# A change to a kernel

A Trainium2 kernel in raw Bass. Each change is traced through the code before it is run; then its result is given, and at the end why.

## The inputs

From the reference program:

~~~python
kernel_name = 'mk_adaln_attn_ffn_d2_seqx_r8_71c9fd'
~~~

The reference program's inputs, by name, type and shape:

~~~text
x: float32 [64, 32, 512]
itok_B_78_3631: int32 [64]
itok_B_0_4: int32 [64]
itok_B_6_15: int32 [64]
itok_B_0_7: int32 [64]
L0_cond_log_dt: float32 [32]
L0_cond_C: float32 [32, 64, 2]
L0_cond_log_A_real: float32 [32, 64]
L0_cond_A_imag: float32 [32, 64]
L0_cond_D: float32 [32]
L0_attn_wq: float32 [512, 6144]
L0_attn_wkv: float32 [512, 8256]
L0_attn_wo: float32 [4096, 512]
L0_cond2_weight: float32 [512, 512]
L0_cond2_bias: float32 [512]
L0_cond2_lora_A: float32 [5, 512, 32]
L0_cond2_lora_B: float32 [512, 32]
L0_ffn_w_gate: float32 [8, 170, 64]
L0_ffn_w_up: float32 [8, 170, 64]
L0_ffn_w_down: float32 [8, 64, 170]
L1_cond_base_weight: float32 [512, 512]
L1_cond_base_bias: float32 [512]
L1_cond_lora_A_w: float32 [32, 16, 512]
L1_cond_lora_B_w: float32 [32, 512, 16]
L1_attn_bv_q: float32 [4, 128]
L1_attn_bv_k: float32 [4, 128]
L1_attn_bv_v: float32 [4, 128]
L1_cond2_W: float32 [512, 512]
L1_cond2_Wr: float32 [8, 512]
L1_cond2_A: float32 [8, 16, 512]
L1_cond2_B: float32 [8, 512, 16]
L1_ffn_W_base: float32 [512, 512]
L1_ffn_b_base: float32 [512]
L1_ffn_W_router: float32 [8, 512]
L1_ffn_b_router: float32 [8]
L1_ffn_lora_A: float32 [8, 512, 16]
L1_ffn_lora_B: float32 [8, 16, 512]
~~~

## The kernel

This version passes the check below. Parts that the changes do not touch are left out, as marked.

~~~python
from contextlib import ExitStack
import numpy as np
import concourse.bass as bass
from concourse import mybir
F32 = mybir.dt.float32
F32R = mybir.dt.float32r
I32 = mybir.dt.int32
U32 = mybir.dt.uint32
ACT = mybir.ActivationFunctionType
ALU = mybir.AluOpType
AX_X = mybir.AxisListType.X
P = 128
BATCH, SEQ, DIM = 64, 32, 512
TOK = BATCH * SEQ
KC = DIM // P
# ... lines 16 to 19 left out
HEADS, DH, DQ = 32, 128, 192
GH = 2
# ... lines 22 to 26 left out
LI, LJ = 16, 32
# ... lines 28 to 40 left out
NE, ER = 8, 16
# ... lines 42 to 61 left out
def constant_table():
# ... lines 63 to 76 left out
    fields = {
# ... lines 78 to 83 left out
        "ident": np.eye(P),
# ... lines 85 to 88 left out
        "iota": np.broadcast_to(np.arange(NE), (P, NE)),
        "count": np.broadcast_to(1 + np.arange(NE), (P, NE)),
        "per_count": np.broadcast_to(1.0 / (1 + np.arange(NE)), (P, NE)),
        "sign_up": sign_up.reshape(P, -1),
        "sign_down": sign_down.reshape(P, -1),
    }
    at, n = {}, 0
    for name, a in fields.items():
# ... lines 97 to 113 stand in the diff
    ctx = ExitStack()
    with ctx:
        def sb(stack, name, shape, dt=F32):
            return stack.enter_context(nc.sbuf_tensor(name, shape, dt))
        def sem(stack, name):
            return stack.enter_context(nc.semaphore(name))
        def overlaid(stack, name, shape):
            with nc.sbuf_tensor(f"{name}_f32", shape, F32) as plain:
                pass
            return plain, sb(stack, name, shape, F32R)
        resid = sb(ctx, "resid", [P, KC, TOK])
        consts = sb(ctx, "consts", [P, t["consts"].shape[1]])
        psum = ctx.enter_context(nc.psum_tensor("psum", [P, 8, TT], F32))
        kernel_rows = nc.dram_tensor("kernel_rows", [SEQ, RROW], F32, kind="Internal").ap()
        t["l1_comp"] = nc.dram_tensor("l1_comp", [P, CROWS * CW], F32, kind="Internal").ap()
        def const(name):
            a, b = CONST[name]
            return consts[:, a:b]
# ... lines 132 to 135 left out
        later = {
            "ffn": sb(ctx, "ffn_small", [P, 24]),
            "l1": sb(ctx, "l1_small", [P, 64]),
            "label_mask": sb(ctx, "label_mask", [P, 2, BATCH]),
            "rows": sb(ctx, "gather_rows", [P, BATCH // ABATCH], U32),
            "lang": sb(ctx, "lang", [P, TOK // P, NE]),
            "rows_now": sb(ctx, "rows_now", [P, AGROUPS], U32),
# ... lines 143 to 149 stand in the diff
        s4d_and_convolution(nc, t, sb, sem, const, consts, resid, psum, kernel_rows, later, hw, v_tok)
        attention(nc, t, sb, sem, overlaid, const, mm3, resid, psum, kept_raw, kept, hw, v_tok)
        attn.close()
        later["ranks_raw"], later["ranks"] = overlaid(ctx, "ranks", [P, 4, TT])
        octonion_ffn(nc, t, sb, sem, overlaid, const, mm3, resid, psum, kept_raw, kept, later)
        layer_one(nc, t, sb, sem, const, mm3, resid, psum, kept_raw, kept, later)
# ... lines 156 to 186 left out
def s4d_and_convolution(nc, t, sb, sem, const, consts, resid, psum, kernel_rows, later, hw, v_tok):
    ctx = ExitStack()
    with ctx:
# ... lines 190 to 196 stand in the diff
        dt, ar = prm[:, 0, :], prm[:, 1, :]
        ai, cr, ci = prm[:, 2, :], prm[:, 3, :], prm[:, 4, :]
# ... lines 199 to 201 left out
        lensi = sb(ctx, "lensi", [P, BATCH], I32)
        lens = sb(ctx, "lens", [P, BATCH])
        mask = sb(ctx, "mask", [P, KC, BATCH])
        theta = sb(ctx, "theta", [P, SEQ, NW])
        turns = sb(ctx, "turns", [P, SEQ, NW])
        mag = sb(ctx, "mag", [P, SEQ, LI + LJ])
        left = sb(ctx, "left", [P, SEQ, LI])
        right = sb(ctx, "right", [P, SEQ, LJ])
# ... lines 210 to 216 stand in the diff
        mask_ready = sem(ctx, "mask_ready")
        trig_ready, trig_done = sem(ctx, "trig_ready"), sem(ctx, "trig_done")
        mag_ready, mag_done = sem(ctx, "mag_ready"), sem(ctx, "mag_done")
# ... lines 220 to 226 stand in the diff
        HALFB = BATCH // 2
        y0 = v_tok[:].rearrange("p h t s n -> p (h t s n)").rearrange("p (c b s) -> p c b s", c=KC, s=SEQ)
        u_all = resid[:].rearrange("p c (b s) -> p c b s", s=SEQ)
        overlapping = bass.AP(tensor=kernel_rows.tensor, offset=0, ap=[[RROW, SEQ], [1, P], [1, DIM]])
        base = theta[:].rearrange("p h n -> p (h n)")[:, 0:3 * OCT * OH * OD // P].rearrange("p (w n) -> p w n", w=3)
        ids_i = sb(ctx, "ids_i", [P, ID_COLS], I32)
        ids = sb(ctx, "ids", [P, ID_COLS])
# ... lines 234 to 269 stand in the diff
            sp.dma_start(l1[:, 0:32], t["l1_small"]).then_inc(later_in, 16)
            sp.dma_start(l1[:, 56:64], t["router_bias"]).then_inc(later_in, 16)
            sp.dma_start(ids_i[:], t["ids"]).then_inc(later_in, 16)
            def store_rows(q):
                sp.wait_ge(rows_ready, q + 1)
                sp.dma_start(kernel_rows[q * NB:(q + 1) * NB, 0:DIM].rearrange("h (i j) -> i h j", i=LI),
                             rows[:, q * NB * LJ:(q + 1) * NB * LJ].rearrange("i (h j) -> i h j", h=NB)
                             ).then_inc(rows_stored, 16)
            def load_hankel(h, b):
                src = overlapping[bass.ds(h, 1), :, :].rearrange("h p n -> (h p) n")
                sp.dma_start(hankel[:, b, :], src).then_inc(hankel_in[b], 16)
            def load_quarter(q):
                sp.wait_ge(rows_stored, 16 * (q + 2))
                for b in range(NB):
                    if q > 0:
# ... lines 285 to 304 stand in the diff
        def _(dve):
            then, tt, ts, stt = chained(dve, step)
            def per_lag(a, n):
                return a.unsqueeze(2).broadcast_to([P, a.shape[1], n])
            def per_position(a, n=NB):
# ... lines 310 to 326 left out
            dve.wait_ge(const_in, 16)
# ... lines 328 to 384 left out
            def mask_turn(q, k):
                dve.wait_ge(conv_done, q * NCB + (k + 1))
                at = slice(q * NB + k * PB, q * NB + (k + 1) * PB)
                y = psum[:, k, :].rearrange("p (s c b) -> p s c b", s=PB, c=KC)
                for half, (dst, sem_done) in enumerate(((y0[:, :, :, at], y_first),
# ... lines 390 to 423 left out
            for k in range(2):
                ts(later["label_mask"][:, k, :], ids[:, 0:BATCH], const("labeler")[:, k:k + 1], 0.5, ALU.is_equal, ALU.mult)
            rows_f = ids[:, BATCH:BATCH + BATCH // ABATCH]
            ts(rows_f, rows_f, 0.0, ADA - 1.0, ALU.max, ALU.min)
            ts(rows_f, rows_f, float(AR), const("adapter_rank"), ALU.mult, ALU.add)
            then(dve.tensor_copy(later["rows"][:], rows_f))
            lang = later["lang"][:]
            tt(lang, ids[:, BATCH + BATCH // ABATCH:].unsqueeze(2).broadcast_to([P, TOK // P, NE]),
               const("iota").unsqueeze(1).broadcast_to([P, TOK // P, NE]), ALU.is_equal)
            ts(lang, lang, 5.0, None, ALU.mult)
            for k in range(NCB - 1):
                mask_turn(QUARTERS - 1, k)
# ... lines 436 to 439 left out
            stt(l1[:, 32:44], psum[:, 4, 4:16], 1.0 / P, l1[:, 44:56], ALU.mult, ALU.mult)
# ... lines 441 to 449 stand in the diff
            act.activation(mag[:], mag[:], ACT.Exp).then_inc(mag_done, 1)
            def sines(q):
# ... lines 452 to 469 stand in the diff
            then, tt, ts, _ = chained(pool, pool_step)
# ... lines 471 to 477 left out
            pool.wait_ge(const_in, 16)
            pool.wait_ge(params_in, 32)
            then(pool.tensor_copy(lens[:], lensi[:]))
            for c in range(KC):
                pool.tensor_scalar(mask[:, c, :], lens[:], const("feature")[:, c:c + 1], None, ALU.is_gt).then_inc(mask_ready, 1)
# ... lines 483 to 485 left out
        @block.tensor
        def _(pe):
            def kernels(q):
                pe.wait_ge(factors_ready, q + 1)
                for h in range(NB):
                    mm = pe.matmul(kernel_bank(q)[:, h * LJ:(h + 1) * LJ], left[:, q * NB + h, :],
                                   right[:, q * NB + h, :], start=True, stop=True)
                mm.then_inc(kernels_done, 1)
            def convolve(q, k):
# ... lines 495 to 537 stand in the diff
            convolve(QUARTERS - 1, NCB - 1)
PROD = {"P1": 0, "P6": 1, "P5": 2, "P2": 3, "P7": 4, "P4": 5, "P3": 6}
# ... lines 540 to 542 left out
VCOLS = 2 * GH * DH
# ... lines 544 to 552 left out
class HeadWeights:
    def __init__(self, stack, sb, sem, overlaid, kept_raw, kept):
        self.wh_raw, self.wh = overlaid(stack, "wh", [P, 8, 2, 2 * DH])
        self.raw = sb(stack, "raw", [P, 3, KC * 2 * DH])
        self.kept_raw, self.kept = kept_raw, kept
        self.raw_in = [sem(stack, f"raw_in{i}") for i in range(3)]
# ... lines 559 to 565 left out
    def blocks(self, kind):
# ... lines 567 to 570 left out
    def part(self, kind, j, low, plain=False):
        if kind == "V":
            at = j * 2 * VCOLS + low * VCOLS
# ... lines 574 to 578 left out
    def high(self, act, it, kind, js, fresh=False):
        w = self.order(it, kind)
        a11, a12, a21, a22 = self.blocks(kind)
        for j in js:
            if j == 0:
                for p, n in self.landed(it, kind):
                    act.wait_ge(self.raw_in[p], n)
            if not fresh and (kind != "V" or j == 0):
                act.wait_ge(self.prod_done, product_count(self.last_user(it, kind), 6 if kind == "V" else min(j, 5)))
            src = {0: a11, 3: a12, 5: a22}[j] if j in (0, 3, 5) else self.part(kind, j, 1, True)
            if j in SUM_OF:
                act.wait_ge(self.sum_done, w * 4 + (SUM_OF[j] + 1))
            act.activation(self.part(kind, j, 0), src, ACT.Copy).then_inc(self.hi_done, 1)
    def sums(self, pool, it, kind, ks, fresh=False):
# ... lines 593 to 595 left out
        for k in ks:
            if k == 0:
                for p, n in self.landed(it, kind):
                    pool.wait_ge(self.raw_in[p], n)
# ... lines 600 to 612 left out
    def low(self, pool, it, kind, js):
        w = self.order(it, kind)
        a11, a12, a21, a22 = self.blocks(kind)
        for j in js:
            src = {0: a11, 3: a12, 5: a22}[j] if j in (0, 3, 5) else self.part(kind, j, 1, True)
# ... lines 618 to 630 left out
    def load_head(self, sp, t, it, q, k):
        kind = f"H{k}"
        (p, _), = self.landed(0, kind)
        before = {"H0": it * 35, "H1": it * 35 + 7, "H2": it * 35 + 28, "H3": it * 35 + 35}[kind]
        wait_apart(sp, self.lo_done, before + 7, self.passed)
        src = t["attn_w"][bass.ds(q * 2 + k // 2, 1), :, 0:2 * KC * GH * DH].rearrange(
            "g p (k a n) -> (g p) k a n", k=2 * KC, a=GH)[:, :, k % 2, :]
        sp.dma_start(self.raw[:, p, :].rearrange("p (k n) -> p k n", k=2 * KC), src).then_inc(self.raw_in[p], 16)
    def load_values(self, sp, t, it, q):
        for half, p in ((0, 2), (1, 0)):
            wait_apart(sp, self.lo_done, it * 35 + (21 + 7 * half), self.passed)
            sp.dma_start(self.raw[:, p, :], t["attn_w"][bass.ds(q * 2 + half, 1), :, VOFF:VOFF + KC * GH * DH]
                         .rearrange("g p n -> (g p) n")).then_inc(self.raw_in[p], 16)
def attention(nc, t, sb, sem, overlaid, const, mm3, resid, psum, kept_raw, kept, hw, v_tok):
    QUADS, HALFTOK = HEADS // 4, 2 * TT
    ctx = ExitStack()
    with ctx:
# ... lines 648 to 674 left out
        block = ctx.enter_context(nc.Block())
# ... lines 676 to 696 left out
        def _(sp):
# ... lines 698 to 701 left out
            def body(it, pair, first=False, turn=False, turned=False, last=False):
                q = it - pair * QUADS
                hw.load_values(sp, t, it, q)
                if turned:
                    sp.wait_ge(y_ready, 14)
                    for c in range(KC):
                        sp.dma_start(resid[:, c, HALFTOK:], t["xT"][c * P:(c + 1) * P, HALFTOK:]).then_inc(x1_in, 16)
# ... lines 709 to 711 left out
                if last:
                    sp.wait_ge(prod_done, product_count(it * SETS + 3, 6))
                    sp.dma_start(kept_raw[:, C2_LO:C2_LO + C2_COLS], t["attn_w"][GROUPS, :, 0:C2_COLS]).then_inc(c2_in, 16)
# ... lines 715 to 722 left out
        def _(pool):
# ... lines 724 to 758 left out
            for i in range(4):
                pool.wait_ge(c2_hi_done, i + 1)
                at = slice(C2_LO + i * C2_PIECE, C2_LO + (i + 1) * C2_PIECE)
# ... lines 762 to 765 left out
        def _(act):
            def combination_high(pair, js):
                for j in js:
                    if j in (1, 2, 4, 5):
                        act.wait_ge(y_sum, pair * 6 + {2: 1, 1: 2, 4: 3, 5: 6}[j])
                        src = yc_raw[:, j, 1, :, :]
                    else:
                        src = y_block(pair, *{0: (0, 0), 3: (1, 0), 6: (1, 1)}[j])
                    if pair:
                        act.wait_ge(prod_done, product_count(QUADS * SETS - 1, j))
                    act.activation(yc[:, j, 0, :, :], src, ACT.Copy).then_inc(y_hi, 1)
            def keep_p1(it, s):
# ... lines 778 to 780 left out
                act.activation(p1, psum[:, product_bank(s, 0), :], ACT.Copy).then_inc(p1_done, 1)
            def keep_p5(it, s, first=False):
# ... lines 783 to 786 left out
                act.activation(p5, psum[:, product_bank(s, 2), :], ACT.Copy).then_inc(p5_done, 1)
# ... lines 788 to 790 left out
            def o_high(T):
                for a in range(GH):
                    act.wait_ge(pv_done, T * GH + (a + 1))
                    act.activation(o_hi[:, a, :], psum[:, 5 + a, :], ACT.Copy).then_inc(o_hi_done, 1)
            def out_high(ow):
                act.wait_ge(o_in, ow * 16 + 16)
                act.activation(wo[:, 0, :], wo_raw[:, 1, :], ACT.Copy).then_inc(wo_hi_done, 1)
            def body(it, pair, first=False, turn=False, turned=False, last=False):
# ... lines 799 to 845 left out
                if last:
                    act.wait_ge(c2_in, 16)
                    for i in range(4):
                        act.activation(kept[:, i * C2_PIECE:(i + 1) * C2_PIECE],
                                       kept_raw[:, C2_LO + i * C2_PIECE:C2_LO + (i + 1) * C2_PIECE],
                                       ACT.Copy).then_inc(c2_hi_done, 1)
# ... lines 852 to 868 left out
        def _(dve):
# ... lines 870 to 880 left out
            def combination_low(pair, j):
                if j in (0, 3, 6):
                    src = y_block(pair, *{0: (0, 0), 3: (1, 0), 6: (1, 1)}[j])
                else:
                    src = yc_raw[:, j, 1, :, :]
# ... lines 886 to 888 left out
                dve.tensor_tensor(yc[:, j, 1, :, :], src, yc[:, j, 0, :, :].bitcast(F32), ALU.subtract).then_inc(y_ready, 1)
# ... lines 890 to 910 left out
            def soft_shift(sm):
                then = chain(sm, 0)
                dve.wait_ge(scores_done, sm + 1)
                blocks = psum[:, 3:5, :].rearrange("p a (s n) -> p (a s) n", n=P)
# ... lines 915 to 1070 left out
        def _(pe):
            def product(it, s, name, fresh=None, start=False):
                j = PROD[name]
                bank = product_bank(s, j)
# ... lines 1075 to 1088 left out
                if kind == "V":
                    for i in range(2):
                        at = slice((2 * (s - 2) + i) * P, (2 * (s - 2) + i + 1) * P)
# ... lines 1092 to 1223 left out
def gather_adapters(pool, t, later, tile):
    now, raw = later["rows_now"], later["ranks_raw"]
    pool.tensor_copy(now[:], later["rows"][:, bass.ds(tile * AGROUPS, AGROUPS)]).then_inc(later["rows_copied"], 1)
    wait_apart(pool, later["rows_copied"], tile + 1, later["passed"])
    for i, src in enumerate((t["ada_a"], t["ada_b"])):
# ... lines 1229 to 1232 left out
def octonion_ffn(nc, t, sb, sem, overlaid, const, mm3, resid, psum, kept_raw, kept, later):
    ctx = ExitStack()
    with ctx:
# ... lines 1236 to 1260 left out
        raw_in = sem(ctx, "l1_raw_in")
# ... lines 1262 to 1265 left out
        def c2(off, n=P):
# ... lines 1267 to 1277 left out
        with nc.Block() as block:
            @block.sync
            def _(sp):
# ... lines 1281 to 1286 left out
                with sp.Fori(1, NT) as tile:
                    for k in range(len(TERN)):
                        sp.wait_ge(tern_ready, tile * len(TERN) + (k + 1 - len(TERN)))
# ... lines 1290 to 1300 stand in the diff
                    wait_apart(act, x_used, tile * KC + (c + 1), passed)
                    act.activation(x_hi[:, c, :], cols(resid, c, tile), ACT.Copy).then_inc(x_hi_done, 1)
                def z_high(tile, c):
                    if c == 0:
                        wait_apart(act, up_done, tile * HT, passed)
                    act.activation(z_hi[:, c, :], cols(zf, c, tile), ACT.Copy).then_inc(z_hi_done, 1)
                def ranks_high(tile):
                    act.wait_ge(masked, tile * 3 + 3)
                    act.activation(rank_hi, rank, ACT.Copy).then_inc(rank_hi_done, 1)
# ... lines 1310 to 1314 left out
                def hidden(tile, last):
                    for h in range(HT):
# ... lines 1317 to 1323 left out
                        act.activation(h_hi[0:r, h % 3, :], hid[0:r, h % 3, :], ACT.Copy).then_inc(h_hi_done, 1)
# ... lines 1325 to 1327 left out
                def sign_ternary(tile, k):
                    act.wait_ge(tern_ready, tile * len(TERN) + (k + 1))
                    w = TERN[k][1]
                    src, dst = tern_dst(k, tile, up_raw, down_raw), tern_dst(k, tile, up, down)
# ... lines 1332 to 1335 left out
                    for i in range(w // run):
                        at = slice(i * run, (i + 1) * run)
                        act.activation(dst[:, at], src[:, at], ACT.Copy,
                                       scale=table[:, bass.ds(first + i, 1)]).then_inc(signed, 1)
                def first_z_high(c):
                    act.activation(z_hi[:, c, :], zf[:, c, 0:TT], ACT.Copy).then_inc(z_hi_done, 1)
# ... lines 1342 to 1365 left out
            def _(dve):
# ... lines 1367 to 1435 left out
            def _(pool):
# ... lines 1437 to 1439 left out
            def _(pe):
# ... lines 1441 to 1500 left out
def layer_one(nc, t, sb, sem, const, mm3, resid, psum, kept_raw, kept, later):
    NM = 2
# ... lines 1503 to 1509 stand in the diff
        misc = sb(ctx, "misc", [P, 2, TT])
        rank, h_kept = misc[:, 0, :], misc[:, 1, :]
        bound, tok, att = (sb(ctx, n, [P, KC, TT]) for n in ("bound", "tok", "att"))
        logit_rows = sb(ctx, "logit_rows", [NM * 2 * NE, TT])
        probe = sb(ctx, "probe", [P, 1])
        table_kept = sem(ctx, "table_kept")
        routers = sb(ctx, "routers", [P, KC, NM, 2, NE], F32R)
        rank_router = sb(ctx, "rank_router", [P, 2, NE], F32R)
# ... lines 1518 to 1520 left out
        gat = sb(ctx, "gat", [P, 12, SUBS * NE])
        gat_i = sb(ctx, "gat_i", [P, SUBS * NE], U32)
        spread = sb(ctx, "spread", [P, SUBS, NE, ER])
        l1_hi_done, l1_ready, prep_step = sem(ctx, "l1_hi_done"), sem(ctx, "l1_ready"), sem(ctx, "prep_step")
        l1_pool_ready = sem(ctx, "l1_pool_ready")
# ... lines 1526 to 1541 left out
        moe_done = sem(ctx, "moe_done")
        out_ready, out_stored = sem(ctx, "out_ready"), sem(ctx, "out_stored")
# ... lines 1544 to 1550 stand in the diff
        def mine(tile, m):
            return resid[:, m, bass.ds(tile * TT, TT)]
        NG, NS = 19, 17
        RB_AT = SUBS * NM * 2 * NE
        with nc.Block() as block:
            @block.sync
            def _(sp):
# ... lines 1558 to 1564 left out
            @block.gpsimd
            def _(pool):
# ... lines 1567 to 1573 left out
                def next_gather(tile):
                    pool.wait_ge(b_ready, tile + 1)
                    pool.wait_ge(a_turned, tile * AGROUPS + AGROUPS)
# ... lines 1577 to 1591 stand in the diff
                next_gather(0)
                with pool.Fori(1, NT - 1) as tile:
# ... lines 1594 to 1596 left out
            @block.scalar
            def _(act):
                def x_high(tile, c):
# ... lines 1600 to 1606 stand in the diff
                    act.wait_ge(table_kept, tile + 1)
                    for g in range(AGROUPS):
                        act.wait_ge(a_turned, tile * AGROUPS + (g + 1))
                        act.activation(a_hi[:, g, :], psum[:, g, :], ACT.Copy).then_inc(a_hi_done, 1)
                    act.wait_ge(gathered, tile * GATHERED + GATHERED)
                    act.activation(b_hi[:], b_raw, ACT.Copy).then_inc(b_hi_done, 1)
                    if first:
                        later_high(1)
# ... lines 1615 to 1621 stand in the diff
                        if m == 0:
                            act.wait_ge(wide_free, tile + 1)
                        act.activation(wide[:, m, :], psum[:, 4 + m, :], ACT.Identity,
                                       bias=small[:, m:m + 1]).then_inc(wide_done, 1)
                    for m in range(KC):
                        act.wait_ge(turned, tile * KC + (m + 1))
                        act.activation(tok[:, m, :], psum[:, m % 2, :], ACT.Copy).then_inc(tok_done, 1)
# ... lines 1629 to 1631 left out
                    for m in range(KC):
                        wait_apart(act, resid_done, tile * KC + (m + 1), act_passed)
                        act.activation(x_hi[:, m, :], mine(tile, m), ACT.Copy).then_inc(x_hi_done, 1)
                    act.wait_ge(rows_done, tile + 1)
                    act.activation(logit_rows[:], psum[0:NM * 2 * NE, 3, :], ACT.Copy).then_inc(rows_saved, 1)
                    for layer in range(NM):
                        act.wait_ge(h_done, tile * NM + (layer + 1))
                        act.activation(h_kept, psum[:, 1 + 2 * layer, :], ACT.Copy).then_inc(h_copied, 1)
# ... lines 1640 to 1643 left out
                        act.activation(r_hi[:], rank, ACT.Copy).then_inc(g_hi_done, 1)
                for c in range(KC):
                    at = slice(c * DIM, (c + 1) * DIM)
                    act.activation(w_hi[:, at], w_raw[:, at], ACT.Copy).then_inc(l1_hi_done, 1)
# ... lines 1648 to 1657 left out
            def _(dve):
# ... lines 1659 to 1702 left out
                def sparsemax_gates(tile, then, k):
# ... lines 1704 to 1710 left out
                    src = srt
                    for d, dst in ((1, cum), (2, alt), (4, cum)):
                        then(dve.tensor_copy(dst[:, :, 0:d], src[:, :, 0:d]))
                        tt(then, dst[:, :, d:], src[:, :, d:], src[:, :, 0:NE - d], ALU.add)
                        src = dst
# ... lines 1716 to 1737 left out
                for c in range(KC):
                    at = slice(c * DIM, (c + 1) * DIM)
                    dve.wait_ge(l1_hi_done, c + 1)
                    dve.tensor_tensor(w_lo[:, at], w_raw[:, at], w_hi[:, at].bitcast(F32), ALU.subtract).then_inc(l1_ready, 1)
# ... lines 1742 to 1788 left out
            def _(pe):
# ... lines 1790 to 1792 left out
                with pe.Fori(0, NT) as tile:
# ... lines 1794 to 1802 left out
                    for g in range(AGROUPS):
                        for c in range(KC):
                            tr = pe.transpose(psum[:, g, c * P:(c + 1) * P], a_raw[:, g, c * P:(c + 1) * P], const("ident"))
                        tr.then_inc(a_turned, 1)
# ... lines 1807 to 1826 left out
                    def turn_and_score(m):
# ... lines 1828 to 1831 left out
                        for i in range(SUBS):
                            tr = pe.transpose(psum[:, m % 2, i * P:(i + 1) * P], wide[:, m, i * P:(i + 1) * P], const("ident"))
                        tr.then_inc(turned, 1)
# ... lines 1835 to 1852 left out
                    def base_products(first, last):
                        for c, m in [(n // KC, n % KC) for n in range(first, last)]:
# ... lines 1855 to 1857 left out
                    def turn_gates(layer):
                        pe.wait_ge(spread_done, tile * NM + (layer + 1))
                        for i in range(SUBS):
# ... lines 1861 to 1867 stand in the diff
                            mm = pe.matmul(psum[0:NM * 2 * NE, 3, :], routers[:, c, :, :, :].rearrange("p l a e -> p (l a e)"),
# ... lines 1869 to 1871 left out
                        mm = mm3(pe, psum[:, 1, :], wt("A2", c * P), xs(c), c == 0, c == KC - 1)
# ... lines 1873 to 1875 left out
                    for i in range(SUBS):
                        at = i * NM * 2 * NE
                        tr = pe.transpose(psum[:, 0, at:at + NM * 2 * NE], logit_rows[:, i * P:(i + 1) * P],
                                          const("ident")[0:NM * 2 * NE, 0:NM * 2 * NE])
                    tr.then_inc(logits_done, 1)
# ... lines 1881 to 1886 left out
                    for i in range(SUBS):
                        at = RB_AT + i * 2 * NE
# ... lines 1889 to 1898 left out
                    for m in range(KC):
                        mm3(pe, psum[:, 4 + m, :], wt("Bf", m * P), (r_hi[:], r_lo[:]), False, True).then_inc(moe_done, 1)
def kernel(**inputs):
# ... lines 1902 to 1905 left out
    def chunks(w, width=None):
        return w.reshape(KC, P, -1).transpose(1, 0, 2).reshape(P, -1)
    def flipped(w):
        return w.reshape(KC, P, -1)[:, ::-1].reshape(KC * P, -1)
    def both(w):
# ... lines 1911 to 1917 stand in the diff
                              both(C[..., 0]), both(C[..., 1])], 1)
    skip = np.zeros((LI, SEQ, LJ), f32)
    skip[LI - 1, :, LJ - 1] = a["L0_cond_D"]
    arrays["skip"] = skip.reshape(LI, -1)
    arrays["zeros"] = np.zeros((SEQ, P), f32)
    arrays["lengths"] = np.broadcast_to(a["itok_B_78_3631"].astype(np.int32), (P, BATCH))
    arrays["consts"] = constant_table()[0]
    wq = flipped(a["L0_attn_wq"].reshape(DIM, HEADS, DQ)[:, :, :DH].reshape(DIM, HEADS * DH))
    wkv = flipped(a["L0_attn_wkv"])
    wo = a["L0_attn_wo"].reshape(GROUPS, GH, DH, DIM)
    def grouped(w):
        return w.reshape(KC, P, GROUPS, GH * DH).transpose(2, 1, 0, 3).reshape(GROUPS, P, -1)
    arrays["attn_w"] = np.concatenate([
        grouped(wq), grouped(wkv[:, :HEADS * DH]), grouped(wkv[:, HEADS * DH:2 * HEADS * DH]),
        wo.transpose(0, 2, 1, 3).reshape(GROUPS, P, -1)], 2)
    lora_a = a["L0_cond2_lora_A"].transpose(1, 0, 2).reshape(DIM, LAB * LR)
    lora_b = np.tile(a["L0_cond2_lora_B"].T, (P // LR, 1))
    c2_w = np.concatenate([chunks(a["L0_cond2_weight"].T), chunks(lora_a), lora_b,
                           np.zeros((P, GW - C2_COLS), f32)], 1)
    arrays["attn_w"] = np.concatenate([arrays["attn_w"], c2_w[None]], 0)
    arrays["c2_bias"] = a["L0_cond2_bias"].reshape(KC, P).T
    j_of, _ = octonion_table()
    ffn = [a["L0_ffn_w_gate"], a["L0_ffn_w_up"], a["L0_ffn_w_down"]]
    arrays["oct_base"] = np.stack([w.reshape(P, -1) for w in ffn], 1)
    gate_up = [w[j_of].transpose(0, 3, 1, 2).reshape(KC, P, HID) for w in ffn[:2]]
    dn = ffn[2][j_of].transpose(0, 3, 1, 2).reshape(HID, DIM)
    dn = np.concatenate([dn, np.zeros((HTP * P - HID, DIM), f32)], 0)
    dn = dn.reshape(NT, HTP // NT, P, DIM).transpose(0, 2, 1, 3).reshape(NT, P, -1)
    arrays["oct_w"] = np.concatenate(gate_up + [dn], 2)
    arrays["ada_a"] = a["L1_cond_lora_A_w"].reshape(ADA * AR, DIM)
# ... lines 1948 to 1961 stand in the diff
    small[:, 20:24], small[:, 24:28], small[:, 28:32] = (a[f"L1_attn_bv_{n}"].T for n in "qkv")
    arrays["l1_small"] = small
    arrays["router_bias"] = np.broadcast_to(a["L1_ffn_b_router"], (P, NE))
    arrays["ids"] = np.concatenate([
        np.broadcast_to(a["itok_B_0_4"].astype(np.int32), (P, BATCH)),
        np.repeat(a["itok_B_6_15"].astype(np.int32), AR).reshape(BATCH // ABATCH, P).T,
        np.repeat(a["itok_B_0_7"].astype(np.int32), SEQ).reshape(TOK // P, P).T], 1)
    nc = bacc.Bacc("TRN2", target_bir_lowering=False, num_devices=1)
    given, handles = {}, {}
    for name, v in arrays.items():
# ... lines 1972 to 1974 left out
    handles["out"] = nc.dram_tensor("outT", (DIM, TOK), F32, kind="ExternalOutput").ap()
# ... lines 1976 to 1978 left out
~~~

## The check

Each version is built for the chip and then run in the instruction-level simulator with its race detector on. The run must end, and the outputs must be finite and agree with the reference within bounds. A version can fail by a data race, a semaphore race, a deadlock, NaN or inf, wrong values, a read of memory that it has not written, or a refusal by the build. The simulator fills memory that was never written with NaN and refuses most reads of bytes that still belong to an earlier tile.

## Change 1, to the kernel above

~~~diff
--- before.py
+++ after.py
@@ -97,17 +97,24 @@
         at[name] = (n, n + a.shape[1])
         n += a.shape[1]
     return np.concatenate(list(fields.values()), 1).astype(np.float32), at
-CW = DIM + P + NE
-CL = DIM + P
-CROWS = KC + 1
-L1_BLOCKS = [("Wc", KC * DIM), ("CC", CROWS * CW), ("A2", KC * P), ("Bf", DIM), ("R2", KC * NE)]
+L1_BLOCKS = [("Wc", KC * DIM), ("W2", KC * DIM), ("Wf", KC * DIM), ("A2", KC * P), ("B2", DIM),
+             ("Af", KC * P), ("Bf", DIM), ("R2", KC * NE), ("Rf", KC * NE)]
 L1_AT, _n = {}, 0
 for _name, _w in L1_BLOCKS:
     L1_AT[_name] = _n
     _n += _w
 L1_COLS = _n
-KEPT_COLS = 8256
-L1_PIECES = [(0, KC * DIM), (KC * DIM, 2 * KC * DIM), (2 * KC * DIM, L1_COLS)]
+L1_PIECES = [(a, min(a + KC * DIM, L1_COLS)) for a in range(0, L1_COLS, KC * DIM)]
+CW = DIM + P + NE
+CL = DIM + P
+CROWS = KC + 1
+ON_CHIP_BLOCKS = [("Wc", KC * DIM), ("CC", CROWS * CW), ("A2", KC * P), ("Bf", DIM), ("R2", KC * NE)]
+ON_CHIP_AT, _n = {}, 0
+for _name, _w in ON_CHIP_BLOCKS:
+    ON_CHIP_AT[_name] = _n
+    _n += _w
+ON_CHIP_COLS = _n
+ON_CHIP_PIECES = [(0, KC * DIM), (KC * DIM, 2 * KC * DIM), (2 * KC * DIM, ON_CHIP_COLS)]
 C2_COLS = KC * DIM + KC * LAB * LR + DIM
 def build_program(nc, t):
     _, CONST = constant_table()
@@ -143,7 +150,7 @@
             "rows_copied": sem(ctx, "rows_copied"), "gathered": sem(ctx, "gathered"),
             "passed": sem(ctx, "gather_passed"),
         }
-        kept_raw, kept = overlaid(ctx, "kept", [P, KEPT_COLS])
+        kept_raw, kept = overlaid(ctx, "kept", [P, L1_COLS])
         attn = ctx.enter_context(ExitStack())
         hw = HeadWeights(attn, sb, sem, overlaid, kept_raw, kept)
         v_tok = sb(attn, "v_tok", [P, 2, 2, SUBS, GH * DH])
@@ -190,7 +197,6 @@
         NW = 2 * LI + LJ
         QUARTERS = 4
         NB = SEQ // QUARTERS
-        XH, XSLOTS = 4, 4
         PB, NCB = TT // (KC * BATCH), 4
         prm = sb(ctx, "prm", [P, 5, SEQ])
         sk = sb(ctx, "sk", [P, 21, 2 * SEQ])
@@ -210,7 +216,7 @@
         skip = sb(ctx, "skip", [LI, SEQ * LJ])
         rows = sb(ctx, "rows", [LI, SEQ * LJ])
         hankel = sb(ctx, "hankel", [P, NB, DIM])
-        xh = sb(ctx, "xh", [P, XSLOTS, XH, KC * BATCH])
+        xh = sb(ctx, "xh", [P, SEQ, KC * BATCH])
         prm_in, params_in, x_in, const_in = (sem(ctx, n) for n in ("prm_in", "params_in", "x_in", "const_in"))
         step, pool_step = sem(ctx, "s4d_step"), sem(ctx, "pool_step")
         small_ready, em1_ready = sem(ctx, "small_ready"), sem(ctx, "em1_ready")
@@ -220,7 +226,7 @@
         factors_ready, kernels_done = sem(ctx, "factors_ready"), sem(ctx, "kernels_done")
         rows_ready, rows_stored = sem(ctx, "rows_ready"), sem(ctx, "rows_stored")
         hankel_in = [sem(ctx, f"hankel_in{i}") for i in range(NB)]
-        xh_in = [sem(ctx, f"xh_in{i}") for i in range(XSLOTS)]
+        xh_ready = sem(ctx, "xh_ready")
         hankel_free = sem(ctx, "hankel_free")
         conv_done, bank_free = sem(ctx, "conv_done"), sem(ctx, "bank_free")
         y_first = sem(ctx, "y_first")
@@ -234,36 +240,38 @@
         ffn, l1 = later["ffn"], later["l1"]
         later_in = sem(ctx, "later_in")
         sums_ready, sums_done = sem(ctx, "sums_ready"), sem(ctx, "sums_done")
-        comp_in = [sem(ctx, f"comp_in{c}") for c in range(KC)]
+        turn_in, comp_in, turned_w, turned_out = (sem(ctx, n) for n in ("turn_in", "comp_in", "turned_w", "turned_out"))
         comp_done, comp_copied, comp_stored = sem(ctx, "comp_done"), sem(ctx, "comp_copied"), sem(ctx, "comp_stored")
         kept_f = hw.kept_raw
-        def comp_part(c, off, n):
-            at = c * (CW + CL) + off
-            return kept_f[:, at:at + n]
+        comp_right = kept_f[:, 0:KC * CW].rearrange("p (c n) -> p c n", c=KC)
+        comp_left = kept_f[:, KC * CW:KC * (CW + CL)].rearrange("p (c n) -> p c n", c=KC)
+        TURN_AT = KC * (CW + CL)
+        TURN_BANKS = (0, 1, 2, 3, 5)
         def comp_stage(i):
-            at = KC * (CW + CL) + i * CW if i < KC else 0
+            at = TURN_AT + i * CW if i < KC else 0
             return kept_f[:, at:at + CW]
         def comp_banks(i):
             wide_bank = (0, 1, 2, 6, 7)[i]
             bank, at = (3, i * (CW - DIM)) if i < 3 else (5, (i - 3) * (CW - DIM))
             return psum[:, wide_bank, :], psum[:, bank, at:at + CW - DIM]
         def kernel_bank(q):
-            bank, at = ((4, 0), (4, NB * LJ), (5, 0), (6, 0))[q]
-            return psum[0:LI, bank, at:at + NB * LJ]
+            at = q % 2 * NB * LJ
+            return psum[0:LI, 4, at:at + NB * LJ]
         block = ctx.enter_context(nc.Block())
         @block.sync
         def _(sp):
             sp.dma_start(prm[:], t["s4d"]).then_inc(prm_in, 16)
             sp.dma_start(consts[:], t["consts"]).then_inc(const_in, 16)
-            for c in range(KC):
-                sp.dma_start(comp_part(c, 0, CW + CL), t["comp_w"][c]).then_inc(comp_in[c], 16)
+            for at, block, width in ((TURN_AT, "W2", KC * DIM), (TURN_AT + KC * DIM, "B2", DIM)):
+                sp.dma_start(kept_f[:, at:at + width], t["l1_w"][:, L1_AT[block]:L1_AT[block] + width]).then_inc(turn_in, 16)
+            for block, a, b in (("Wf", 0, DIM), ("Af", DIM, CL), ("Rf", CL, CW)):
+                sp.dma_start(comp_right[:, :, a:b], t["l1_w"][:, L1_AT[block]:L1_AT[block] + KC * (b - a)]
+                             .rearrange("p (c n) -> p c n", c=KC)).then_inc(comp_in, 16)
             sp.dma_start(skip[:], t["skip"]).then_inc(params_in, 16)
             sp.dma_start(lensi[:], t["lengths"]).then_inc(params_in, 16)
             sp.dma_start(kernel_rows[:, DIM:RROW], t["zeros"]).then_inc(rows_stored, 16)
-            def load_channels(n):
-                sp.dma_start(xh[:, n % XSLOTS, :, :], t["xS"][n].rearrange("p (h n) -> p h n", h=XH)).then_inc(xh_in[n % XSLOTS], 16)
-            for n in range(XSLOTS):
-                load_channels(n)
+            for c in range(KC):
+                sp.dma_start(resid[:, c, :], t["xT"][c * P:(c + 1) * P, :]).then_inc(x_in, 16)
             for k in range(2):
                 hw.load_head(sp, t, 0, 0, k)
             sp.dma_start(ffn[:, 0:4], t["c2_bias"]).then_inc(later_in, 16)
@@ -285,20 +293,15 @@
                         used = hankel_free if b % PB < PB - 1 else conv_done
                         sp.wait_ge(used, (q - 1) * NCB + b // PB + 1)
                     load_hankel(q * NB + b, b)
-                    if 0 < q < QUARTERS - 1 and b % XH == XH - 1:
-                        load_channels(2 * q + 2 + b // XH)
             store_rows(0)
             load_quarter(0)
             for q in range(1, QUARTERS):
                 store_rows(q)
                 load_quarter(q)
-            for c in range(KC):
-                sp.dma_start(resid[:, c, 0:TOK // 2], t["xT"][c * P:(c + 1) * P, 0:TOK // 2]).then_inc(x_in, 16)
             sp.wait_ge(factors_ready, QUARTERS)
             sp.dma_start(base, t["oct_base"]).then_inc(later_in, 16)
-            at = KC * (CW + CL)
             sp.wait_ge(comp_copied, 2 * CROWS)
-            sp.dma_start(t["l1_comp"][:, 0:KC * CW], kept_f[:, at:at + KC * CW]).then_inc(comp_stored, 16)
+            sp.dma_start(t["l1_comp"][:, 0:KC * CW], kept_f[:, TURN_AT:TURN_AT + KC * CW]).then_inc(comp_stored, 16)
             sp.dma_start(t["l1_comp"][:, KC * CW:], comp_stage(KC)).then_inc(comp_stored, 16)
             sp.wait_ge(comp_stored, 32)
         @block.vector
@@ -441,9 +444,17 @@
             tt(l1[:, 8:12], l1[:, 32:36], l1[:, 36:40], ALU.mult)
             then(dve.tensor_copy(l1[:, 12:16], l1[:, 40:44]))
             mask_turn(QUARTERS - 1, NCB - 1)
-            dve.wait_ge(x_in, 16 * KC)
         @block.scalar
         def _(act):
+            def turned_weights(k):
+                act.wait_ge(turned_w, k + 1)
+                bank = psum[:, TURN_BANKS[k], :]
+                if k < KC:
+                    act.activation(comp_left[:, k, 0:DIM], bank, ACT.Copy).then_inc(turned_out, 1)
+                else:
+                    act.activation(comp_left[:, :, DIM:], bank.rearrange("p (c n) -> p c n", c=KC), ACT.Copy).then_inc(turned_out, 1)
+            for k in range(KC + 1):
+                turned_weights(k)
             act.wait_ge(small_ready, 2)
             act.activation(sk[:, 8, :], sk[:, 7, :], ACT.Sin).then_inc(trig_done, 1)
             act.wait_ge(mag_ready, 1)
@@ -452,18 +463,32 @@
                 part = slice(q * NB, (q + 1) * NB)
                 act.wait_ge(trig_ready, q + 1)
                 act.activation(theta[:, part, :], theta[:, part, :], ACT.Sin).then_inc(trig_done, 1)
-            def composite_out(first, last):
-                for i in range(first, last):
-                    act.wait_ge(comp_done, i + 1)
-                    act.activation(comp_stage(i)[:, 0:DIM], comp_banks(i)[0], ACT.Copy).then_inc(comp_copied, 1)
-                for i in range(first, last):
-                    act.activation(comp_stage(i)[:, DIM:], comp_banks(i)[1], ACT.Copy).then_inc(comp_copied, 1)
+            def by_channel(q):
+                if q == 0:
+                    act.wait_ge(x_in, 16 * KC)
+                at = slice(q * NB, (q + 1) * NB)
+                act.activation(xh[:, at, :].rearrange("p s (c b) -> p s c b", c=KC), u_all[:, :, :, at].rearrange("p c b s -> p s c b"),
+                               ACT.Copy).then_inc(xh_ready, 1)
+            def composite_wide(i):
+                act.wait_ge(comp_done, i + 1)
+                act.activation(comp_stage(i)[:, 0:DIM], comp_banks(i)[0], ACT.Copy).then_inc(comp_copied, 1)
+            def composite_narrow(i):
+                act.activation(comp_stage(i)[:, DIM:], comp_banks(i)[1], ACT.Copy).then_inc(comp_copied, 1)
             sines(0)
-            composite_out(0, 3)
+            by_channel(0)
+            for i in range(3):
+                composite_wide(i)
+            for i in range(3):
+                composite_narrow(i)
             sines(1)
-            composite_out(3, CROWS)
+            for q in range(1, QUARTERS):
+                by_channel(q)
             sines(2)
+            composite_wide(3)
             sines(3)
+            composite_wide(4)
+            composite_narrow(3)
+            composite_narrow(4)
             hw.high(act, 0, "H0", range(7), fresh=True)
         @block.gpsimd
         def _(pool):
@@ -495,43 +520,48 @@
                 pe.wait_ge(bank_free, q * NCB + (k + 1))
                 for s in range(PB):
                     h = k * PB + s
-                    n = (q * NB + h) // XH
-                    pe.wait_ge(xh_in[n % XSLOTS], 16 * (n // XSLOTS + 1))
+                    pe.wait_ge(xh_ready, q + 1)
                     pe.wait_ge(hankel_in[h], 16 * (q + 1))
                     for d in range(KC):
                         a = (s * KC + d) * BATCH
                         mm = pe.matmul(psum[:, k, a:a + (KC - d) * BATCH], hankel[:, h, (KC - 1 - d) * P:(KC - d) * P],
-                                       xh[:, n % XSLOTS, h % XH, 0:(KC - d) * BATCH], start=(d == 0), stop=(d == KC - 1))
+                                       xh[:, q * NB + h, 0:(KC - d) * BATCH], start=(d == 0), stop=(d == KC - 1))
                     if s < PB - 1:
                         mm.then_inc(hankel_free, 1)
                 mm.then_inc(conv_done, 1)
             def composite(i):
+                wide_part, narrow_part = comp_banks(i)
                 for c in range(KC):
-                    if i == 0:
-                        pe.wait_ge(comp_in[c], 16)
-                    left_cols = comp_part(c, CW + i * P, P)
-                    wide_part, narrow_part = comp_banks(i)
-                    pe.matmul(wide_part, left_cols, comp_part(c, 0, DIM), start=(c == 0), stop=(c == KC - 1))
-                    mm = pe.matmul(narrow_part, left_cols, comp_part(c, DIM, CW - DIM), start=(c == 0), stop=(c == KC - 1))
+                    left_cols = comp_left[:, c, i * P:(i + 1) * P]
+                    pe.matmul(wide_part, left_cols, comp_right[:, c, 0:DIM], start=(c == 0), stop=(c == KC - 1))
+                    mm = pe.matmul(narrow_part, left_cols, comp_right[:, c, DIM:], start=(c == 0), stop=(c == KC - 1))
                 mm.then_inc(comp_done, 1)
-            for i in range(3):
-                composite(i)
+            def turn_weights():
+                pe.wait_ge(const_in, 16)
+                pe.wait_ge(turn_in, 32)
+                for k in range(KC + 1):
+                    for c in range(KC):
+                        at = TURN_AT + (c * DIM + k * P if k < KC else KC * DIM + c * P)
+                        tr = pe.transpose(psum[:, TURN_BANKS[k], c * P:(c + 1) * P], kept_f[:, at:at + P], const("ident"))
+                    tr.then_inc(turned_w, 1)
+            turn_weights()
+            pe.wait_ge(comp_in, 48)
+            pe.wait_ge(turned_out, CROWS)
+            composite(0)
+            composite(1)
             kernels(0)
-            composite(3)
+            composite(2)
             pe.wait_ge(comp_copied, 6)
             for q in range(QUARTERS):
                 convolve(q, 0)
                 convolve(q, 1)
                 if q < QUARTERS - 1:
-                    if q == 1:
-                        pe.wait_ge(comp_copied, 2 * CROWS)
                     kernels(q + 1)
                 convolve(q, 2)
-                if q == 0:
+                if q < QUARTERS - 1:
                     convolve(q, 3)
-                    composite(KC)
-                elif q < QUARTERS - 1:
-                    convolve(q, 3)
+                if q < 2:
+                    composite(3 + q)
             pe.wait_ge(sums_ready, 1)
             pe.matmul(psum[:, 4, 0:3], const("ones"), ffn[:, 4:7], start=True, stop=True).then_inc(sums_done, 1)
             pe.matmul(psum[:, 4, 4:16], const("ones"), l1[:, 32:44], start=True, stop=True).then_inc(sums_done, 1)
@@ -1290,11 +1320,12 @@
                         load(tile, k)
                 sp.wait_ge(z_done, NT * KC)
                 raw = kept_raw
-                first, after = L1_AT["CC"], L1_AT["A2"]
-                sp.dma_start(raw[:, 0:first], t["l1_w"][:, 0:first]).then_inc(raw_in, 16)
-                sp.dma_start(raw[:, first:after], t["l1_comp"]).then_inc(raw_in, 16)
-                sp.dma_start(raw[:, after:L1_COLS], t["l1_w"][:, first:]).then_inc(raw_in, 16)
-                sp.wait_ge(raw_in, 16 * 3)
+                loads = (("Wc", t["l1_w"], L1_AT["Wc"], KC * DIM), ("CC", t["l1_comp"], 0, CROWS * CW),
+                         ("A2", t["l1_w"], L1_AT["A2"], KC * P), ("Bf", t["l1_w"], L1_AT["Bf"], DIM + KC * NE))
+                for block, src, at, width in loads:
+                    to = ON_CHIP_AT[block]
+                    sp.dma_start(raw[:, to:to + width], src[:, at:at + width]).then_inc(raw_in, 16)
+                sp.wait_ge(raw_in, 16 * len(loads))
             @block.scalar
             def _(act):
                 def x_high(tile, c):
@@ -1503,7 +1534,7 @@
     ctx = ExitStack()
     with ctx:
         w_raw, w_lo = kept_raw, kept
-        w_hi = sb(ctx, "w1_hi", [P, L1_COLS], F32R)
+        w_hi = sb(ctx, "w1_hi", [P, ON_CHIP_COLS], F32R)
         x_hi, x_lo = (sb(ctx, n, [P, KC, TT], F32R) for n in ("x1_hi", "x1_lo"))
         r_hi, r_lo = (sb(ctx, n, [P, TT], F32R) for n in ("r_hi", "r_lo"))
         wide = sb(ctx, "wide", [P, KC, TT])
@@ -1544,7 +1575,7 @@
         act_passed, dve_passed = sem(ctx, "act_passed"), sem(ctx, "dve_passed")
         pe_passed = sem(ctx, "pe_passed")
         def wt(block, off, n=P):
-            a = L1_AT[block] + off
+            a = ON_CHIP_AT[block] + off
             return w_hi[:, a:a + n], w_lo[:, a:a + n]
         def cc(row, off, n=P):
             return wt("CC", row * CW + off, n)
@@ -1577,15 +1608,15 @@
                     pool.wait_ge(gathered, tile * GATHERED + GATHERED)
                     gather_adapters(pool, t, later, tile + 1)
                 low_parts(0)
-                for k, (a, b) in enumerate(L1_PIECES[1:]):
+                for k, (a, b) in enumerate(ON_CHIP_PIECES[1:]):
                     pool.wait_ge(prep_step, k + 1)
                     pool.tensor_tensor(w_lo[:, a:b], w_raw[:, a:b], w_hi[:, a:b].bitcast(F32),
                                        ALU.subtract).then_inc(l1_pool_ready, 1)
-                pool.wait_ge(l1_pool_ready, len(L1_PIECES) - 1)
+                pool.wait_ge(l1_pool_ready, len(ON_CHIP_PIECES) - 1)
                 for i, w in enumerate((w_hi, w_lo)):
-                    at = L1_AT["CC"]
+                    at = ON_CHIP_AT["CC"]
                     both = w[:, at:at + CROWS * CW].bitcast(F32).rearrange("p (c n) -> p c n", c=CROWS)[:, :, CL:]
-                    pool.tensor_copy(routers[:, :, 0, i, :], w[:, L1_AT["R2"]:L1_COLS].bitcast(F32)
+                    pool.tensor_copy(routers[:, :, 0, i, :], w[:, ON_CHIP_AT["R2"]:ON_CHIP_COLS].bitcast(F32)
                                      .rearrange("p (c e) -> p c e", c=KC)).then_inc(l1_pool_ready, 1)
                     pool.tensor_copy(routers[:, :, 1, i, :], both[:, 0:KC, :]).then_inc(l1_pool_ready, 1)
                     pool.tensor_copy(rank_router[:, i, :], both[:, KC, :]).then_inc(l1_pool_ready, 1)
@@ -1600,7 +1631,7 @@
                     wait_apart(act, x_used, tile * KC + (c + 1), act_passed)
                     act.activation(x_hi[:, c, :], mine(tile, c), ACT.Copy).then_inc(x_hi_done, 1)
                 def later_high(k):
-                    a, b = L1_PIECES[k]
+                    a, b = ON_CHIP_PIECES[k]
                     act.activation(w_hi[:, a:b], w_raw[:, a:b], ACT.Copy).then_inc(prep_step, 1)
                 def work(tile, first=False):
                     act.activation(probe[:], const("count")[:, 0:1], ACT.Sigmoid).then_inc(table_kept, 1)
@@ -1615,7 +1646,7 @@
                     act.wait_ge(rank_masked, tile + 1)
                     act.activation(r_hi[:], rank, ACT.Copy).then_inc(r_hi_done, 1)
                     if first:
-                        for k in range(2, len(L1_PIECES)):
+                        for k in range(2, len(ON_CHIP_PIECES)):
                             later_high(k)
                     for m in range(KC):
                         act.wait_ge(base_done, tile * KC + (m + 1))
@@ -1861,7 +1892,7 @@
                             tr = pe.transpose(psum[:, 2, i * P:(i + 1) * P], spread[:, i, :, :].rearrange("p e r -> p (e r)"),
                                               const("ident"))
                         tr.then_inc(gateT_done, 1)
-                    pe.wait_ge(l1_pool_ready, len(L1_PIECES) + 5)
+                    pe.wait_ge(l1_pool_ready, len(ON_CHIP_PIECES) + 5)
                     for c in range(KC):
                         pe.wait_ge(x_ready, tile * KC + (c + 1))
                         for i in range(2):
@@ -1911,7 +1942,6 @@
         return np.concatenate([w.T, w.T], 0)
     arrays = {}
     arrays["xT"] = a["x"].reshape(TOK, DIM).T
-    arrays["xS"] = a["x"].reshape(BATCH, SEQ // 4, 4, KC, P).transpose(1, 4, 2, 3, 0).reshape(SEQ // 4, P, -1)
     log_dt = np.broadcast_to(a["L0_cond_log_dt"], (P, SEQ))
     C = a["L0_cond_C"]
     arrays["s4d"] = np.stack([log_dt, both(a["L0_cond_log_A_real"]), both(a["L0_cond_A_imag"]),
@@ -1948,14 +1978,14 @@
     arrays["ada_b"] = a["L1_cond_lora_B_w"].transpose(0, 2, 1).reshape(ADA * AR, DIM)
     blocks = {
         "Wc": chunks(a["L1_cond_base_weight"].T),
+        "W2": chunks(a["L1_cond2_W"].T), "Wf": chunks(a["L1_ffn_W_base"].T),
         "A2": chunks(a["L1_cond2_A"].reshape(NE * ER, DIM).T),
+        "B2": a["L1_cond2_B"].transpose(0, 2, 1).reshape(NE * ER, DIM),
+        "Af": chunks(a["L1_ffn_lora_A"].transpose(1, 0, 2).reshape(DIM, NE * ER)),
         "Bf": a["L1_ffn_lora_B"].reshape(NE * ER, DIM),
-        "R2": chunks(a["L1_cond2_Wr"].T),
+        "R2": chunks(a["L1_cond2_Wr"].T), "Rf": chunks(a["L1_ffn_W_router"].T),
     }
-    arrays["l1_w"] = np.concatenate([blocks[n] for n, _ in L1_BLOCKS if n != "CC"], 1)
-    arrays["comp_w"] = np.concatenate([
-        a["L1_ffn_W_base"].T, a["L1_ffn_lora_A"].transpose(1, 0, 2).reshape(DIM, NE * ER), a["L1_ffn_W_router"].T,
-        a["L1_cond2_W"], a["L1_cond2_B"].transpose(1, 0, 2).reshape(DIM, NE * ER)], 1).reshape(KC, P, CW + CL)
+    arrays["l1_w"] = np.concatenate([blocks[n] for n, _ in L1_BLOCKS], 1)
     small = np.zeros((P, 32), f32)
     small[:, 0:4] = a["L1_cond_base_bias"].reshape(KC, P).T
     small[:, 4:8] = a["L1_ffn_b_base"].reshape(KC, P).T
~~~

### Trace

1. Hunks in order.
- Module constants: `L1_BLOCKS` loses "CC" and gains W2, Wf, B2, Af, Rf. `ON_CHIP_*` is the old table under new names.
- `kept` is sized by `L1_COLS`.
- `xh` becomes `[P, SEQ, KC * BATCH]`. `xh_in[]` becomes `xh_ready`, filled by ScalarE from `resid`.
- `comp_part` becomes `comp_right`, `comp_left` and `TURN_AT`, with `turn_in`, `turned_w`, `turned_out` and one `comp_in`.
- `kernel_bank` uses bank 4 only, by `q % 2`.
- SP loads W2, B2, Wf, Af, Rf and all of `xT`. The late half load and the `dve.wait_ge(x_in, ...)` go.
- ScalarE gains `turned_weights` and `by_channel`, with a new composite order. PE gains transposes and another composite order.
- The FFN's final load is four DMAs. Layer one switches to `ON_CHIP_*`. The host arrays change.

2. Column tables. L1: Wc 0, W2 2048, Wf 4096, A2 6144, B2 6656, Af 7168, Bf 7680, R2 8192, Rf 8224, end 8256. So `kept` keeps exactly its old 8256 columns. ON_CHIP: Wc 0, CC 2048 (5*648 = 3240), A2 5288, Bf 5800, R2 6312, end 6344. `CW`, `CL` and `CROWS` are still defined at module level before use. Whether an unprinted line names `KEPT_COLS` or `L1_AT["CC"]` cannot be seen.

3. Space. `xh` grows from 16384 to 32768 bytes. Visible sums during S4D: resid 32768, kept 33024, wh 16384, raw 12288, v_tok 16384, together 110848. The S4D tensors are prm 640, sk 5376, theta 8192, turns 8192, mag 6144, left 2048, right, skip and rows 4096 each, hankel 16384, xh 32768, lens, lensi and mask 1536, ids about 700, together about 94270. That makes about 205120 against about 212992 usable. `consts` and the `later` tensors take part of the remaining 7.7 KiB. ident costs 512 bytes and the small tensors about 1.5 KiB. The sign tables and lines 199 to 201 are left out, so this total cannot be closed exactly.

4. Kept layout in S4D. `comp_right` is 0..2592, `comp_left` 2592..5152, `TURN_AT` = 5152. W2 fills 5152..7200 and B2 7200..7712. Stages 0 to 3 are 5152..7744, below 8256. Does stage 0 overwrite W2 before PE has read it? `composite_wide(0)` waits `comp_done` 1, and PE reaches composite 0 only after its transposes and `pe.wait_ge(turned_out, CROWS)`. Stage 4 sits at 0..648 over `comp_right`. Its write waits `comp_done` 5, when all composite matmuls have read. No overlap survives.

5. Are the transposed values the old ones? W2[p, c*512+n] = W[n, cP+p]. The block at `c * DIM + k * P` transposes to row j, column cP+p of bank k: W[kP+j, cP+p]. That is row chunk k of W, copied to `comp_left[:, k, 0:DIM]`, as `comp_w` had. B2[er, d] at `KC * DIM + c * P` gives B[cP+j, er], copied to `comp_left[:, c, DIM:]`. Wf, Af and Rf land at 0:512, 512:640 and 640:648 with widths KC*512, KC*128 and KC*8. The order matches the old right-hand part.

6. Early PSUM use. Transposes fill banks 0, 1, 2, 3, 5, and ScalarE copies bank k after `turned_w` k+1 while PE is in another bank. PE waits all five copies before composite 0. Composites 0 to 2 use wide banks 0, 1, 2 and bank 3 at 0, 136, 272. Do ScalarE reads of bank 3 meet a PE write? Narrow copies 0 to 2 come after `composite_wide(2)`, which waits `comp_done` 3. PE enters convolve only after `comp_copied` 6. Each narrow group is finished before the next `start`, so cleared bits do no harm.

7. Composites 3 and 4 use wide banks 6 and 7, narrow bank 5 at 0 and 136. Could `composite_narrow(3)` read bank 5 while composite 4 writes it? ScalarE runs it after `composite_wide(4)`, which waits `comp_done` 5. The order is therefore safe. The removed wait for `2 * CROWS` guarded the old kernels in banks 5 and 6, which no longer hold kernels.

8. `kernel_bank`: bank 4 halves 0 and 256 alternate. Can `kernels(1)` write bank 4 while VectorE reads kernel 0? It follows `convolve(0, 1)` on PE, which waits `hankel_in[h]` 16. Those loads follow `rows_stored` 32, and that store waits `rows_ready` 1, given by the consumer of the bank. For q = 1 and 2 the waits are 32 and 48 in the same chain. At the end, the sums in bank 4 follow convolve(3, 2), behind rows 3. The VectorE lines are left out, but `rows_ready` must follow the row write.

9. Channel data. `u_all[p, c, b, s]` = xT[cP+p, b*32+s]. `xh[p, s, c*64+b]` takes it. The old `xS[n, p, h, c, b]` with s = 4n+h is the same value. Operands are three free dims plus the partition, SBUF to SBUF. `convolve` indexes `q * NB + h`, giving 0..7, 8..15, up to 31, and waits `xh_ready` q+1. First trip waits 1, last waits 4, supplied by four increments.

10. Does y overwrite x before it is copied? `attention` reloads the second half of `resid`, so `mask_turn` evidently writes part of y there; that destination is left out. With `at` = positions q*8+2k.., it waits `conv_done`, which follows `xh_ready` q+1, so the copy of those positions is done. `by_channel(1)` may overlap `mask_turn(0, k)`, but their s positions differ (8..15 against 0..7), interleaved elements without a common byte. Then `x1_in` restores that half. The first half stays x.

11. Removed `dve.wait_ge(x_in, 16 * KC)`: ScalarE now waits x_in 64 in `by_channel(0)`, and VectorE is behind it through PE. SP queues these DMAs early with no wait in front that depends on ScalarE.

12. Progress. ScalarE: turns (need DMA and PE), Sin, Exp, sines 0, channel 0, wide 0 to 2. Composite 2 follows `kernels(0)`, needing factors 1, which follows sines 0. Then sines 1, channels 1 to 3, sines 2, wide 3. Composite 3 follows convolve(0, 3) and `kernels(1)`, needing sines 1. Wide 4 needs convolve(1, 3) and `kernels(2)`, so sines 2. Sines 3 stands before wide 4. `kernels(3)` needs sines 3, which waits only on composite 3. No cycle. The old order had the fifth composite copied before sines 2, so convolve(0, 3) cannot have needed the later sines.

13. Final load: "Bf" reads 7680..8224, Bf then R2, into 5800..6344. A2 reads 6144..6656 into 5288. CC is 3240 wide into 2048. The wait is 64 for four DMAs. `block` and `at` are function locals, so the decorators' `block` is untouched. `cc`, `wt` and the router slices use `ON_CHIP_AT`.

14. Weighing: no fault was found. The riskiest new access is the ScalarE read of `resid` in `by_channel` beside VectorE's y writes; `pe.wait_ge(xh_ready, q + 1)` closes it. What is left is the unsummed space and names in unprinted lines. The forecast is a pass.

Verdict before the run: it passes the check (chance of passing: 82 in 100).

### Result

The version passed the check. It also gave the right result on a Trainium2 chip.

## Why change 1 passed

A near version deadlocked:

~~~text
DeadlockException: Deadlock detected!
simulate(): machine quiescent with 53 timeline(s) still parked — deadlock:
  core 0 I-236: parked on SemWait { wait: SyncWait { sync_type: semaphore, id: 123, ant_name: Some("mag_done"), wait_mode: sem_ge_imm, wait_value: Some(1), wait_reg: None }, receive_overhead_ns: 11 }
  core 0 I-468: parked on SemWait { wait: SyncWait { sync_type: semaphore, id: 146, ant_name: Some("turned_w"), wait_mode: sem_ge_imm, wait_value: Some(1), wait_reg: None }, receive_overhead_ns: 8 }
[cut]
~~~

From that version to this one (the hunks that bear on the fault; 3 others are left out):

~~~diff
--- before.py
+++ after.py
@@ -513,5 +530,27 @@
                         mm.then_inc(hankel_free, 1)
                 mm.then_inc(conv_done, 1)
+            def composite(i):
+                wide_part, narrow_part = comp_banks(i)
+                for c in range(KC):
+                    left_cols = comp_left[:, c, i * P:(i + 1) * P]
+                    pe.matmul(wide_part, left_cols, comp_right[:, c, 0:DIM], start=(c == 0), stop=(c == KC - 1))
+                    mm = pe.matmul(narrow_part, left_cols, comp_right[:, c, DIM:], start=(c == 0), stop=(c == KC - 1))
+                mm.then_inc(comp_done, 1)
+            def turn_weights():
+                pe.wait_ge(const_in, 16)
+                pe.wait_ge(turn_in, 32)
+                for k in range(KC + 1):
+                    for c in range(KC):
+                        at = TURN_AT + (c * DIM + k * P if k < KC else KC * DIM + c * P)
+                        tr = pe.transpose(psum[:, TURN_BANKS[k], c * P:(c + 1) * P], kept_f[:, at:at + P], const("ident"))
+                    tr.then_inc(turned_w, 1)
+            turn_weights()
+            pe.wait_ge(comp_in, 48)
+            pe.wait_ge(turned_out, CROWS)
+            composite(0)
+            composite(1)
             kernels(0)
+            composite(2)
+            pe.wait_ge(comp_copied, 6)
             for q in range(QUARTERS):
                 convolve(q, 0)
~~~

The easiest place to break is the new handshake that opens ScalarE's queue. `turned_weights(0)` stands before `Sin`, `Exp` and everything else there, and waits on `act.wait_ge(turned_w, k + 1)`. In the printed code only `tr.then_inc(turned_w, 1)` in `turn_weights()` raises that semaphore. PE calls it first, behind `const_in` 16 and `turn_in` 32. SP issues those loads (`consts`, W2, B2) with no wait in front. All five banks are turned before PE waits `turned_out` 5, so neither queue needs the other too early.

The near version keeps ScalarE's waits but lacks the PE function and its call. I-468 is parked on `turned_w` at 1, which is ScalarE's first wait. I-236 is parked on `mag_done` at 1. That increment sits on the later `Exp`, so it follows from the first stall. The message does not name the waiting engine, and the rest is cut.

The rule comes from the code: a wait needs an increment that its queue order lets happen. After that, `pe.wait_ge(turned_out, CROWS)` keeps composite 0 off `comp_left` and the turned banks until ScalarE has copied them, and `pe.wait_ge(xh_ready, q + 1)` puts convolution behind the copy out of `resid`.

The trace in hindsight. Steps 4, 6 and 12 decided it: transposes first, then the copies, then the composites, with no cycle.

Step 8: "For q = 1 and 2 the waits are 32 and 48" holds for `hankel_in`, where PE waits `16 * (q + 1)`. The `rows_stored` waits for the same q, `16 * (q + 2)`, are 48 and 64.

Step 12: "which waits only on composite 3" is false. `sines(3)` also has its own `act.wait_ge(trig_ready, q + 1)`, a wait for 4.

That does not change the conclusion. Step 8 rested on left-out VectorE lines for `rows_ready`, and step 10 on a guessed second destination of `mask_turn`. Step 3 left the space sum open, and step 2 left unprinted uses of `KEPT_COLS`. The passing build settles those two, and the simulator and chip runs show no fault in the others.

To carry over. When work moves from the host into a producer on one engine and a consumer at the head of another engine's queue, check that each new wait has a printed increment and that the producer's own waits need nothing queued behind that consumer.
